# A change to a kernel

A Trainium2 kernel in Tile for eight cores. Each change is traced through the code before it is run; then its result is given, and at the end why.

## The inputs

From the reference program:

~~~python
kernel_name = 'mk_flamingo_gated_d1_seqx_r4_59e8da'
~~~

The reference program's inputs, by name, type and shape, before any split over the cores:

~~~text
x: bfloat16 [4, 512, 512]
fside_BxS2xS2_0: bfloat16 [4, 512, 512]
ctx_1024: bfloat16 [4, 512, 256]
g_xattn: bfloat16 [1]
g_ffn: bfloat16 [1]
L0_ffn_gate_w: bfloat16 [16, 512]
L0_ffn_w_gate: bfloat16 [16, 512, 352]
L0_ffn_w_up: bfloat16 [16, 512, 352]
L0_ffn_w_down: bfloat16 [16, 352, 512]
L0_ffn_ws_gate: bfloat16 [512, 704]
L0_ffn_ws_up: bfloat16 [512, 704]
L0_ffn_ws_down: bfloat16 [704, 512]
~~~

## The kernel

This version passes the check below. Parts that the changes do not touch are left out, as marked.

~~~python
import concourse.bass as bass
from concourse import mybir
from concourse.libnrt import ArmIdentity, get_dma_mask_from_physical
F32 = mybir.dt.float32
BF = mybir.dt.bfloat16
F16 = mybir.dt.float16
I32 = mybir.dt.int32
U32 = mybir.dt.uint32
ALU = mybir.AluOpType
AF = mybir.ActivationFunctionType
AX = mybir.AxisListType
E = mybir.EngineType
GROUPS = [list(range(8))]
CORES = ("core_a", "core_b", "hbm")
PAIRS = ("core_a", "core_b")
EPS = 1e-6
LN_EPS = 1e-5
MAGIC = 1536.0
BIG = 2048.0
ROWS = 2304
MCH = [(0, 128), (128, 128), (256, 96)]
SCH = [(0, 128), (128, 128), (256, 128), (384, 128), (512, 128), (640, 64)]
def input_shard_spec():
    return {
        "x": (PAIRS, "hbm", None),
        "fside_BxS2xS2_0": (PAIRS, None, None),
        "ctx_1024": (PAIRS, None, None),
        "L0_ffn_w_gate": (CORES, None, None),
        "L0_ffn_w_up": (CORES, None, None),
        "L0_ffn_w_down": (CORES, None, None),
    }
def kernel(tc, ins, outs):
    nc = tc.nc
    V, S, G, T = nc.vector, nc.scalar, nc.gpsimd, nc.tensor
# ... lines 35 to 37 left out
    def after(ins_, *events):
        for e in events:
            tc.add_manual_dep(
                ins_.ins, e.ins.name,
                mybir.DependencyInfo(mybir.DependencyClass.Sync, mybir.DependencyReason.DATA),
                reason="load order",
            )
        return ins_
# ... lines 46 to 53 left out
    ):
        def st(shape, dt=F32, name=None, pool=None, **k):
            return (pool or sp).tile(shape, dt, name=name, **k)
        def ps(shape, dt=F32):
            return pp.tile(shape, dt, name="ps", tag="ps")
        def fl(t):
            return t[:].rearrange("p a b -> p (a b)")
        pid = nc.partition_id()
        x_sb = st([128, 2, 512], BF, "x_sb", wp)
        for j in range(2):
            nc.sync.dma_start(out=x_sb[:, j], in_=x_in[0, j * 128:(j + 1) * 128])
        w_sb = st([128, 4, 512], BF, "w_sb", wp)
        for c in range(2):
            nc.sync.dma_start(out=w_sb[:, 2 * c:2 * c + 2], in_=w_in[0, 256 * c:256 * c + 256].rearrange("(c p) d -> p c d", p=128))
        dw_sb = st([128, 4, 256], BF, "dw_sb", wp)
        gw_sb = st([16, 512], BF, "gw_sb", wp)
        nc.sync.dma_start(out=gw_sb[:], in_=ins["L0_ffn_gate_w"][:, :])
        gx_sb = st([128, 2], BF, "gx_sb", wp)
        nc.sync.dma_start(out=gx_sb[:, 0:1], in_=ins["g_xattn"][:].rearrange("(o k) -> o k", o=1).broadcast_to([128, 1]))
        nc.sync.dma_start(out=gx_sb[:, 1:2], in_=ins["g_ffn"][:].rearrange("(o k) -> o k", o=1).broadcast_to([128, 1]))
        par = pid % 2
        spp = nc.sync.partition_id()
        for o in range(2):
            at = ((spp + o) % 2) * 128
            nc.sync.dma_start(out=dw_sb[:, :, o * 128:o * 128 + 128], in_=dw_in[0].rearrange("(c p) i -> p c i", p=128)[:, :, bass.ds(at, 128)])
        xg = nc.dram_tensor("xg", [2560, 512], BF)
        wt = nc.dram_tensor("wt", [2560, 16], F16)
        yp = nc.dram_tensor("yp", [ROWS, 512], BF)
        e255d = nc.dram_tensor("e255d", [16, 512], BF)
        amx_all = st([128, 8, 8], F32, "amx_all")
        ama_all = st([128, 8, 3], F32, "ama_all")
        wq = st([128, 2, 514], F32, "wq")
        m_all = st([128, 8, 32], F16, "m_all")
        parts = [st([128, 8, 256], BF, f"parts{q}") for q in range(4)]
        fin_all = [st([128, 8, 256], BF, f"fin_all{q}") for q in range(4)]
        zero = st([128, 1024], BF, "zero", cp)
        V.memset(zero[:, 0:512], 0.0)
        lneps = st([128, 1], F32, "lneps", cp)
        V.memset(lneps[:], LN_EPS)
        warm = st([128, 1], F32, "warm", cp)
        def table(f):
            S.activation(warm[:], lneps[:], f)
        table(AF.Sqrt)
        iota_i = st([128, 128], I32, "iota_i", cp)
        G.iota(iota_i[:], pattern=[[1, 128]], base=0, channel_multiplier=0)
        col_i = st([128, 1], I32, "col_i", cp)
        G.iota(col_i[:], pattern=[[0, 1]], base=0, channel_multiplier=1)
        iota_f = st([128, 128], F32, "iota_f", cp)
        V.tensor_copy(iota_f[:], iota_i[:])
        col = st([128, 1], F32, "col", cp)
        V.tensor_copy(col[:], col_i[:])
        id32 = st([128, 128], F32, "id32", cp)
        V.tensor_scalar(out=id32[:], in0=iota_f[:], scalar1=col[:], scalar2=None, op0=ALU.is_equal)
        idb = st([128, 128], BF, "idb", cp)
        V.tensor_copy(idb[:], id32[:])
        id16 = st([128, 128], F16, "id16", cp)
        S.copy(id16[:], id32[:])
        hot = fp.tile([128, 512], F32, name="hot")
        def heat(n, cols=512):
            for _ in range(n):
                T.matmul(hot[:, 0:cols], zero[:, 0:128], zero[:, 0:cols], start=True, stop=True)
        heat(6)
        cc_ctx = tc.collective(
            replica_groups=GROUPS, sems=16,
            shared_outs=[amx_all[:], ama_all[:], wq[:], xg[:, :], wt[:, :], m_all[:], e255d[:, :]]
            + [t[:] for t in parts] + [t[:] for t in fin_all],
        )
        with cc_ctx as cc:
            sems = cc.sems
            def send(i, dst, src, **kind):
                return cc.remote_dma_broadcast_einops(dst, src, remote_sem=sems[i], **kind)
            def bcast(i, dst, src, **kind):
                inc = send(i, dst, src, **kind)
                return cc.wait_inc(sems[i], inc, acquire=[dst])
            def stats(src, j, mv):
                b6 = rp.tile([128, 6], F32, name="b6")
                V.bn_stats(out=b6[:], in_=src)
                V.bn_aggr(out=mv[:, j], in_=b6[:])
            def rowbc(colt, n, b=None, lo=0):
                b = b or ps([128, n, 128])
                for c in range(n):
                    T.transpose(b[:, lo + c], colt[:, lo + c:lo + c + 1].broadcast_to([128, 128]), id32[:])
                return b
# ... lines 137 to 158 left out
            def iota_part(i):
                G.tensor_scalar(out=iotaL[:, 32 * i:32 * i + 32], in0=iota_i[:, 32 * i:32 * i + 32].unsqueeze(2).broadcast_to([128, 32, 16]), scalar1=-BIG, scalar2=None, op0=ALU.add)
            iota_part(0)
            mv = st([128, 2, 2], F32, "mv")
            sd = st([128, 2], F32, "sd")
            rs = st([128, 2], F32, "rs")
# ... lines 165 to 168 left out
            for j in range(2):
                stats(x_sb[:, j], j, mv)
                S.activation(sd[:, j:j + 1], mv[:, j, 1:2], AF.Sqrt, bias=lneps[:])
            pT = []
            for j in range(2):
                V.reciprocal(rs[:, j:j + 1], sd[:, j:j + 1])
                V.tensor_scalar(out=xn[:, j], in0=x_sb[:, j], scalar1=mv[:, j, 0:1], scalar2=rs[:, j:j + 1], op0=ALU.subtract, op1=ALU.mult)
                p = ps([128, 4, 128])
                for c in range(4):
                    T.transpose(p[:, c], xn[:, j, c * 128:(c + 1) * 128], id32[:])
                pT.append(p)
            heat(4)
            for c in range(2):
                S.activation(aw[:, 2 * c:2 * c + 2], w_sb[:, 2 * c:2 * c + 2], AF.Abs)
            ta = st([128, 2, 512], BF, "ta")
            V.tensor_tensor(out=ta[:, 0], in0=aw[:, 0], in1=aw[:, 1], op=ALU.max)
            V.tensor_reduce(out=amx[:, 0], in_=pT[0][:], axis=AX.X, op=ALU.max, apply_absolute_value=True)
            V.tensor_reduce(out=amx[:, 1], in_=pT[1][:], axis=AX.X, op=ALU.max, apply_absolute_value=True)
            got1 = bcast(0, amx_all[:], fl(amx), repeat="R p f -> S p R f")
            G.memset(zero[:, 512:1024], 0.0)
            iota_part(1)
            iota_part(2)
            for j in range(2):
                S.activation(ax[:, j], xn[:, j], AF.Abs)
            t1w = st([128, 512], BF, "t1w")
            V.tensor_tensor(out=ta[:, 1], in0=aw[:, 2], in1=aw[:, 3], op=ALU.max)
            V.tensor_tensor(out=t1w[:], in0=ta[:, 0], in1=ta[:, 1], op=ALU.max)
            def colmax_t(t, n):
                p = ps([128, n, 128], BF)
                for c in range(n):
                    T.transpose(p[:, c], t[:, c * 128:(c + 1) * 128], idb[:])
                return p
            def colmax(p, n, name):
                m = st([128, n], F32, name + "m")
                V.tensor_reduce(out=m[:], in_=p[:], axis=AX.X, op=ALU.max, apply_absolute_value=True)
                m1 = st([128, n], F32, name + "m1")
                V.tensor_scalar(out=m1[:], in0=m[:], scalar1=EPS, scalar2=None, op0=ALU.max)
                r = st([128, n], F32, name + "r")
                V.reciprocal(r[:], m1[:])
                return r
            gwc = st([16, 512], F32, "gwc", cp)
            gsum = st([16, 1], F32, "gsum", cp)
            gmean = st([16, 1], F32, "gmean", cp)
            gwT = st([128, 4, 16], F32, "gwT", cp)
            cp_ = colmax_t(t1w, 4)
            gjunk = st([16, 512], BF, "gjunk", cp)
            S.activation(gjunk[:], gw_sb[:], AF.Copy, accum_out=gsum[:])
            pm1 = st([128, 4], F32, "pm1")
            V.tensor_reduce(out=pm1[:], in_=amx_all[:, bass.ds((pid // 2) * 2, 2)].rearrange("p r (j c) -> p c r j", c=4), axis=AX.XY, op=ALU.max)
            wr = colmax(cp_, 4, "cw")
            dwT = st([128, 2, 512], BF, "dwT")
# ... lines 220 to 226 left out
            def cd_max(o):
                V.tensor_reduce(out=cdm[:, o:o + 1], in_=dwT[:, o], axis=AX.X, op=ALU.max, apply_absolute_value=True)
# ... lines 229 to 235 left out
            def load_expert(k, got=None):
                a = st([128, 4, 352], BF, f"wg{k}", wp)
                ld = nc.sync.dma_start(out=a[:], in_=ins["L0_ffn_w_gate"][k].rearrange("(c p) i -> p c i", p=128))
                if got is not None:
                    after(ld, got)
                b = st([128, 4, 352], BF, f"wu{k}", wp)
                nc.sync.dma_start(out=b[:], in_=ins["L0_ffn_w_up"][k].rearrange("(c p) i -> p c i", p=128))
                c = st([128, 3, 512], BF, f"wd{k}", wp)
                nc.sync.dma_start(out=c[:, 0:2], in_=ins["L0_ffn_w_down"][k, 0:256].rearrange("(c p) h -> p c h", p=128))
                nc.sync.dma_start(out=c[0:96, 2], in_=ins["L0_ffn_w_down"][k, 256:352])
                wg.append(a); wu.append(b); wd.append(c)
            load_expert(0)
            def smooth(mx, n, wr, name):
                pm = mx
                q = st([128, n], F32, name + "q")
                V.scalar_tensor_tensor(out=q[:], in0=pm[:], scalar=EPS, in1=wr[:], op0=ALU.max, op1=ALU.mult)
                s = st([128, n], F32, name + "s")
                S.activation(s[:], q[:], AF.Sqrt)
                s2 = st([128, n], F32, name + "s2")
                V.tensor_scalar(out=s2[:], in0=s[:], scalar1=EPS, scalar2=None, op0=ALU.max)
                r = st([128, n], F32, name + "r")
                V.reciprocal(r[:], s2[:])
                return s2, r
# ... lines 259 to 266 left out
            def scales(rm, sc, inv):
                V.tensor_scalar(out=sc, in0=rm, scalar1=EPS, scalar2=1.0 / 127.0, op0=ALU.max, op1=ALU.mult)
                V.reciprocal(inv, sc)
            def rowmax(mag, row, acc, n):
                junk = rp.tile([128, n], BF, name=f"junk{n}")
                V.tensor_tensor_reduce(out=junk[:], in0=mag, in1=row, scale=1.0, scalar=0.0, op0=ALU.mult, op1=ALU.max, accum_out=acc)
            def quant(src, inv, nk, eng=None):
                q = rp.tile([128, nk * 128], F16, name=f"q{nk}{eng is V}")
                if eng is V:
                    V.tensor_scalar(out=q[:], in0=src, scalar1=inv, scalar2=MAGIC, op0=ALU.mult, op1=ALU.add)
                else:
                    S.activation(q[:], src, AF.Copy, scale=inv, bias=MAGIC)
                p = ps([128, nk, 128], F16)
                for k in range(nk):
                    T.transpose(p[:, k], q[:, k * 128:(k + 1) * 128], id16[:])
                return p
            def evac(eng, dst, p):
                if eng is S:
                    S.activation(dst, p[:], AF.Copy, bias=-MAGIC)
                else:
                    V.tensor_scalar(out=dst, in0=p[:], scalar1=-MAGIC, scalar2=None, op0=ALU.add)
# ... lines 288 to 301 left out
            def mine(t, i):
                return t[:, bass.ds(par + 2 * i, 1)].rearrange("p o d -> p (o d)")
            def w_max(i):
                rowmax(mine(aw, i), fl(sb), w1_(wm, i), 512)
            def x_max(j):
                rowmax(ax[:, j], fl(rb), w1_(xm, j), 512)
            def sc_(rm, sc):
                V.tensor_scalar(out=sc, in0=rm, scalar1=EPS, scalar2=1.0 / 127.0, op0=ALU.max, op1=ALU.mult)
# ... lines 310 to 331 left out
            for arm in tc.SwitchCoreId([E.Pool], n=128):
# ... lines 333 to 336 left out
                cc.remote_dma(wq[:, 1], wq[:, 0], remote_sem=sems[4], pid=to.pnc, routing_id=to.rid, dma_engine_mask=mask)
                gotp = cc.wait_inc(sems[4], bin(back).count("1"), acquire=[wq[:, 1]])
            xscb_p = rowbc(xsc, 2)
            xscb = st([128, 256], F32, "xscb")
# ... lines 341 to 368 left out
            def hid(o, i):
                V.scalar_tensor_tensor(out=hs[:, o, i], in0=hp[o, i][:], scalar=w1_(scales_of(o), i), in1=xscb[:], op0=ALU.mult, op1=ALU.mult)
                if i == 0:
                    S.activation(sg[:, o], hs[:, o, 0], AF.Silu)
            def unit(o):
                V.tensor_tensor(out=aT[:, o], in0=sg[:, o], in1=hs[:, o, 1], op=ALU.mult)
            def unit_max(o):
                V.tensor_reduce(out=ama[:, o:o + 1], in_=aT[:, o], axis=AX.X, op=ALU.max, apply_absolute_value=True)
# ... lines 377 to 386 left out
            for c in range(4):
                T.transpose(pg[:, c], gwc[:, c * 128:(c + 1) * 128], id32[0:16, 0:16])
            got2 = bcast(1, ama_all[:], ama[:], repeat="R p f -> S p R f")
            xT = xs[:, 0].bitcast(BF).rearrange("p (j c q) -> p j c q", j=2, c=4)
            pxT = ps([128, 2, 4, 128], BF)
            for j in range(2):
                for c in range(4):
                    T.transpose(pxT[:, j, c], x_sb[:, j, c * 128:(c + 1) * 128], idb[:])
            table(AF.Sqrt)
            S.copy(gwT[:], pg[:])
            S.copy(xT, pxT[:])
            tmp3 = st([128, 4, 16], F32, "tmp3")
            def split3(eng, src, pieces, n):
                t = tmp3[:, 0:n]
                eng.tensor_copy(pieces[:, :, 0], src[:])
                eng.tensor_tensor(out=t, in0=src[:], in1=pieces[:, :, 0], op=ALU.subtract)
                eng.tensor_copy(pieces[:, :, 1], t)
                eng.tensor_tensor(out=pieces[:, :, 2], in0=t, in1=pieces[:, :, 1], op=ALU.subtract)
            def sum3(out_, p):
                V.tensor_reduce(out=out_[:], in_=p[:].rearrange("p a s e -> p a e s"), axis=AX.X, op=ALU.add)
            gw3 = st([128, 4, 3, 16], BF, "gw3")
            split3(G, gwT, gw3, 4)
            lgx_p = ps([128, 2, 3, 16])
            heat(11)
            fl2 = st([128, 2], F32, "fl2")
            V.scalar_tensor_tensor(out=fl2[:], in0=ama[:, 0:2], scalar=EPS, in1=dr[:], op0=ALU.max, op1=ALU.mult)
            V.tensor_scalar(out=fl2[:], in0=fl2[:], scalar1=EPS * EPS, scalar2=None, op0=ALU.max)
            load_expert(1, gotp)
            wsd = st([128, 6, 512], BF, "wsd", wp)
            after(nc.sync.dma_start(out=wsd[:, 0:5], in_=ins["L0_ffn_ws_down"][0:640].rearrange("(c p) h -> p c h", p=128)), got2)
            nc.sync.dma_start(out=wsd[0:64, 5], in_=ins["L0_ffn_ws_down"][640:704])
            nc.sync.dma_start(out=xg[1024:1280].rearrange("(p j) d -> p (j d)", j=2), in_=zero[:, 0:1024])
            nc.sync.dma_start(out=wt[1024:1280].rearrange("(p j) d -> p (j d)", j=2), in_=zero[:, 0:32].bitcast(F16))
            yz = yp[:, :].rearrange("(q p j) d -> p q (j d)", p=128, j=2)
            def zero_rows(q0, q1):
                return nc.sync.dma_start(out=yz[:, q0:q1], in_=zero[:, 0:1024].unsqueeze(1).broadcast_to([128, q1 - q0, 1024]))
            zero_rows(0, 5)
            pair = (pid // 2) * 2 + (pid + 1) % 2
            q3 = st([128, 2], F32, "q3")
            V.tensor_tensor(out=q3[:], in0=ama_all[:, bass.ds(pair, 1), 1:3].rearrange("p o c -> p (o c)"), in1=dr[:], op=ALU.mult)
            V.tensor_tensor(out=q3[:], in0=q3[:], in1=fl2[:], op=ALU.max)
            s3 = st([128, 2], F32, "s3")
            S.activation(s3[:], q3[:], AF.Sqrt)
            r3 = st([128, 2], F32, "r3")
            V.reciprocal(r3[:], s3[:])
            asT = st([128, 2, 256], F32, "asT")
            dm = st([128, 4], F32, "dm")
            am = st([128, 2], F32, "am")
            dsc = st([128, 4], F32, "dsc")
            dinv = st([128, 4], F32, "dinv")
            asc = st([128, 2], F32, "asc")
            ainv = st([128, 2], F32, "ainv")
            dst = st([128, 4], F32, "dst")
            dqT = st([128, 2, 512], BF, "dqT")
            aqT = st([128, 2, 256], BF, "aqT")
            def ds_mul(eng, o, half):
                cs = slice(256 * half, 256 * half + 256)
                if eng is S:
                    S.activation(ws[:, o, cs], dwT[:, o, cs], AF.Copy, scale=s3[:, o:o + 1])
                else:
                    V.tensor_scalar(out=ws[:, o, cs], in0=dwT[:, o, cs], scalar1=s3[:, o:o + 1], scalar2=None, op0=ALU.mult)
            def rows(src, b):
                p = ps([128, 2, 256])
                for c in range(2):
                    for o in range(2):
                        T.transpose(p[:, c, o * 128:(o + 1) * 128], src[:, o, 256 * b + c * 128:256 * b + c * 128 + 128], id32[:])
                return p
            qd = st([128, 4, 256], F16, "qd")
            qb = ws[:, 0].bitcast(BF).rearrange("p (a b) -> p a b", a=4)
            def quant_pair(p, inv, dst_, engs, ev, at=None):
                q = [rp.tile([128, 256], F16, name=f"qd{engs[c] is V}")[:] if at is None else qd[:, at + c] for c in range(2)]
# ... lines 458 to 468 left out
            def ints(c):
                V.tensor_scalar(out=qb[:, c], in0=qd[:, c], scalar1=-MAGIC, scalar2=None, op0=ALU.add)
            def row_max(p, m):
                V.tensor_reduce(out=m, in_=p[:], axis=AX.X, op=ALU.max, apply_absolute_value=True)
# ... lines 473 to 498 left out
            dscb_p = rowbc(dst, 4)
            dscb = st([128, 512], F32, "dscb")
            te0 = quant_pair(pd0, dinv[:, 0:2], dqT[:, :, 0:256], (S, S), V, 0)
            te1 = quant_pair(pd1, dinv[:, 2:4], dqT[:, :, 256:512], (S, S), V, 2)
            sc_(am[:], asc[:])
            sum3(lgx, lgx_p)
            V.reciprocal(ainv[:], asc[:])
            ints(0)
            ta_ = quant_pair(pa_, ainv, aqT[:], (S, V), V)
# ... lines 508 to 510 left out
            evac(S, dqT[:, :, 0:256], te0)
            S.copy(dscb[:], fl(dscb_p))
            gs_ = st([128, 4, 16], F32, "gs_")
            gs3 = st([128, 4, 3, 16], BF, "gs3")
            gp = ps([128, 2, 3, 16])
            gq = st([128, 2, 16], F32, "gq")
            gq3 = st([128, 2, 3, 16], BF, "gq3")
            G.tensor_tensor(out=gs_[:], in0=gwT[:], in1=dst[:].unsqueeze(2).broadcast_to([128, 4, 16]), op=ALU.mult)
            split3(G, gs_, gs3, 4)
            for k in range(2):
                for c in range(4):
                    T.matmul(gp[:, k].rearrange("p s e -> p (s e)"), qb[:, c, k * 128:(k + 1) * 128], gs3[:, c].rearrange("p s e -> p (s e)"), start=(c == 0), stop=(c == 3))
            evac(V, dqT[:, :, 256:512], te1)
            evac(V, aqT[:], ta_)
            sum3(gq, gp)
            split3(V, gq, gq3, 2)
            x1 = st([128, 2, 512], F32, "x1")
            m8 = st([128, 2, 8], F32, "m8")
            i8 = st([128, 2, 8], U32, "i8")
            mv2 = st([128, 2, 2], F32, "mv2")
            sd2 = st([128, 2], F32, "sd2")
            rs2 = st([128, 2], F32, "rs2")
            nb = st([128, 2], F32, "nb")
            nrs = st([128, 2], F32, "nrs")
            xb = st([128, 2, 512], BF, "xb")
            t1 = st([128, 2, 512], F32, "t1")
            yp_ = []
            for j in range(2):
                y = ps([128, 512])
                for k in range(2):
                    T.matmul(y[:], aqT[:, k, j * 128:(j + 1) * 128], dqT[:, k], start=(k == 0), stop=(k == 1))
                yp_.append(y)
            hiT = st([128, 4, 256], BF, "hiT")
            o12 = st([128, 2, 2, 16], F32, "o12")
            own = st([128, 2, 16], F16, "own")
            lg = st([128, 2, 16], F32, "lg")
            b6 = st([128, 6], F32, "b6x")
            S.activation(t1[:, 1], yp_[1][:], AF.Copy, scale=asc[:, 1:2])
            G.tensor_tensor(out=t1[:, 1], in0=t1[:, 1], in1=dscb[:], op=ALU.mult)
            V.scalar_tensor_tensor(out=t1[:, 0], in0=yp_[0][:], scalar=asc[:, 0:1], in1=dscb[:], op0=ALU.mult, op1=ALU.mult)
            lg2 = ps([128, 2, 3, 16])
            for j in range(2):
                for k in range(2):
                    T.matmul(lg2[:, j].rearrange("p s e -> p (s e)"), aqT[:, k, j * 128:(j + 1) * 128], gq3[:, k].rearrange("p s e -> p (s e)"), start=(k == 0), stop=(k == 1))
            heat(6)
            V.tensor_tensor(out=x1[:, 0], in0=t1[:, 0], in1=x_sb[:, 0], op=ALU.add)
            sum3(lg, lg2)
            V.bn_stats(out=b6[:], in_=x1[:, 0])
            V.scalar_tensor_tensor(out=lg[:, 0], in0=lg[:, 0], scalar=asc[:, 0:1], in1=lgx[:, 0], op0=ALU.mult, op1=ALU.add)
            V.bn_aggr(out=mv2[:, 0], in_=b6[:])
            V.scalar_tensor_tensor(out=lg[:, 1], in0=lg[:, 1], scalar=asc[:, 1:2], in1=lgx[:, 1], op0=ALU.mult, op1=ALU.add)
            for j in range(2):
                V.max(out=m8[:, j], in_=lg[:, j])
            G.tensor_tensor(out=x1[:, 1], in0=t1[:, 1], in1=x_sb[:, 1], op=ALU.add)
            heat(6)
            z = st([128, 2], F32, "z")
            e2 = st([128, 2, 2], F32, "e2")
            def gather_x(j, lo=0, hi=512):
                return send(3, xg[1280 * j:1280 * j + 1024, lo:hi].rearrange("(r p) d -> r p d", r=8), xb[:, j, lo:hi], repeat="R p f -> S R p f", local_sem=sems[14])
            S.activation(sd2[:, 0:1], mv2[:, 0, 1:2], AF.Sqrt, bias=lneps[:])
            V.reciprocal(rs2[:, 0:1], sd2[:, 0:1])
            V.tensor_scalar(out=xb[:, 0], in0=x1[:, 0], scalar1=mv2[:, 0, 0:1], scalar2=rs2[:, 0:1], op0=ALU.subtract, op1=ALU.mult)
            inc = gather_x(0, 0, 256)
            for j in range(2):
                V.max_index(out=i8[:, j], in_max=m8[:, j], in_values=lg[:, j])
            for e in range(2):
                V.tensor_tensor(out=o12[:, e], in0=iota_f[:, 0:16].unsqueeze(1).broadcast_to([128, 2, 16]), in1=i8[:, :, e:e + 1].broadcast_to([128, 2, 16]), op=ALU.is_equal)
            V.tensor_tensor(out=own[:], in0=o12[:, 0], in1=o12[:, 1], op=ALU.add)
            bcast(2, m_all[:], fl(own), repeat="R p f -> S p R f")
            inc += gather_x(0, 256, 512)
            sum1 = st([128, 2], F32, "sum1")
            nmean = st([128, 1], F32, "nmean")
            S.activation(t1[:, 1], x1[:, 1], AF.Copy, accum_out=sum1[:, 0:1])
            S.activation(nmean[:], sum1[:, 0:1], AF.Copy, scale=-1.0 / 512.0)
            S.activation(t1[:, 1], x1[:, 1], AF.Square, bias=nmean[:], accum_out=sum1[:, 1:2])
            S.activation(sd2[:, 1:2], sum1[:, 1:2], AF.Sqrt, bias=lneps[:], scale=1.0 / 512.0)
            Mk = st([128, 2, 16], F16, "Mk")
            Mkf = fl(Mk)
            cnt = st([32, 1], F16, "cnt")
            ge = st([128, 2, 16], F32, "ge")
            lo = st([128, 2, 16], F16, "lo")
            heat(5)
            R = st([128, 2, 16, 2], F16, "R")
            L = st([128, 2, 128, 16], F16, "L")
            idx = st([128, 2, 2], U32, "idx")
            row = st([128, 2, 2], U32, "row")
            spare = st([128, 2, 2], F32, "spare")
            xe = st([128, 2, 2, 512], BF, "xe")
            xw = st([128, 2, 2, 16], F16, "xw")
            table(AF.Exp)
            V.reciprocal(rs2[:, 1:2], sd2[:, 1:2])
            V.tensor_scalar(out=xb[:, 1], in0=x1[:, 1], scalar1=nmean[:], scalar2=rs2[:, 1:2], op0=ALU.add, op1=ALU.mult)
            inc += gather_x(1)
            heat(2)
            pxb = []
            for j in range(2):
                p = ps([128, 4, 128], BF)
                for c in range(4):
                    T.transpose(p[:, c], xb[:, j, c * 128:(c + 1) * 128], idb[:])
                pxb.append(p)
                heat(1)
            V.tensor_scalar(out=nrs[:], in0=rs2[:], scalar1=-1.0, scalar2=None, op0=ALU.mult)
            V.tensor_copy(Mk[:].rearrange("p k (r j) -> p k r j", j=2),
                          m_all[:].rearrange("p r (j e) -> p r j e", j=2)[:, :, :, bass.ds(pid * 2, 2)].rearrange("p r j k -> p k r j"))
            pcnt = ps([32, 1])
            T.matmul(pcnt[:], Mkf, ones[:, 0:1], start=True, stop=True)
            pos = ps([128, 2, 16])
            T.matmul(fl(pos), utri[:], Mkf, start=True, stop=False)
            T.matmul(fl(pos), nbig[:], Mkf, start=False, stop=False)
            V.tensor_tensor(out=nb[:], in0=m8[:, :, 0], in1=nrs[:], op=ALU.mult)
            V.tensor_copy(cnt[:], pcnt[:])
            T.matmul(fl(pos), cnt[:].broadcast_to([32, 128]), ut32[:], start=False, stop=True)
            heat(2)
            V.tensor_scalar(out=ge[:], in0=pos[:], scalar1=128.0 - BIG, scalar2=None, op0=ALU.is_ge)
            V.scalar_tensor_tensor(out=lo[:], in0=ge[:], scalar=-128.0, in1=pos[:], op0=ALU.mult, op1=ALU.add)
            G.tensor_tensor(out=R[:, :, :, 1], in0=vc[:].unsqueeze(1).broadcast_to([128, 2, 16]), in1=ge[:], op=ALU.mult)
            G.tensor_tensor(out=R[:, :, :, 0], in0=vc[:].unsqueeze(1).broadcast_to([128, 2, 16]), in1=R[:, :, :, 1], op=ALU.subtract)
            for j in range(2):
                hc = S.copy(hiT[:, :, j * 128:(j + 1) * 128], pxb[j][:])
                if j == 0:
                    after(zero_rows(5, 7), hc)
            for j in range(2):
                ex = rp.tile([128, 16], F32, name="ex")
                S.activation(ex[:], lg[:, j], AF.Exp, bias=nb[:, j:j + 1], scale=rs2[:, j:j + 1], accum_out=z[:, j:j + 1])
                S.activation(e2[:, j], m8[:, j, 0:2], AF.Exp, bias=nb[:, j:j + 1], scale=rs2[:, j:j + 1])
            table(AF.Silu)
            pi_ = ps([128, 2, 32, 2])
            pi = [pi_[:, k] for k in range(2)]
            def slots(k, i):
                V.tensor_tensor(out=L[:, k, :, i:i + 8], in0=iotaL[:, :, i:i + 8], in1=lo[:, k, i:i + 8].unsqueeze(1).broadcast_to([128, 128, 8]), op=ALU.is_equal)
            last_gather = [None]
            def locate(k):
                for i in range(16):
                    T.matmul(pi[k], L[:, k, :, i], R[:, k, i].unsqueeze(1).broadcast_to([128, 32, 2]), start=(i == 0), stop=(i == 15))
            def index(k):
                V.tensor_scalar(out=idx[:, k], in0=pi[k][:, 0], scalar1=1024.0, scalar2=None, op0=ALU.add)
            def rows(k):
                V.scalar_tensor_tensor(out=spare[:, k], in0=pi[k][:, 0], scalar=0.0, in1=dump[:], op0=ALU.is_equal, op1=ALU.mult)
                V.scalar_tensor_tensor(out=row[:, k], in0=pi[k][:, 0], scalar=1024.0, in1=spare[:, k], op0=ALU.add, op1=ALU.add)
            def gather(k):
                for hh in range(2):
                    last_gather[0] = G.indirect_dma_start(out=xe[:, k, hh], out_offset=None, in_=xg[:, :],
                                         in_offset=bass.IndirectOffsetOnAxis(ap=idx[:, k, hh:hh + 1], axis=0))
            aS = st([128, 6, 256], BF, "aS")
            def up_mm(wt, xT, o, n):
                p = ps([128, 256])
                for k in range(4):
                    T.matmul(p[0:n], wt[:, k, o:o + n], xT[:, k], start=(k == 0), stop=(k == 3))
                return p
            def up_act(dst, pgt, put, n):
                gs = rp.tile([128, 256], F32, name="gs")
                S.activation(gs[0:n], pgt[0:n], AF.Silu)
                V.tensor_tensor(out=dst, in0=gs[0:n], in1=put[0:n], op=ALU.mult)
            def up_piece(wt_g, wt_u, xT, dst, o, n):
                up_act(dst, up_mm(wt_g, xT, o, n), up_mm(wt_u, xT, o, n), n)
            def shared(m):
                o, n = SCH[m]
                up_piece(wsg, wsu, hiT, aS[0:n, m], o, n)
            def weigh(k):
                for hh in (1, 0):
                    G.indirect_dma_start(out=xw[:, k, hh], out_offset=None, in_=wt[:, :],
                                         in_offset=bass.IndirectOffsetOnAxis(ap=idx[:, k, hh:hh + 1], axis=0))
# ... lines 673 to 683 left out
            up_act(aS[:, 0], sg0, su0, 128)
            cc.wait_inc(sems[3], inc, acquire=[xg[:, :]])
            gather(0)
            rz = st([128, 2], F32, "rz")
            V.reciprocal(rz[:], z[:])
            ew = st([128, 2, 2], F32, "ew")
            w12 = st([128, 2, 2, 16], F32, "w12")
            wown = st([128, 2, 16], F16, "wown")
            V.tensor_tensor(out=ew[:], in0=e2[:], in1=rz[:].unsqueeze(2).broadcast_to([128, 2, 2]), op=ALU.mult)
            for e in range(2):
                V.tensor_tensor(out=w12[:, e], in0=o12[:, e], in1=ew[:, :, e:e + 1].broadcast_to([128, 2, 16]), op=ALU.mult)
            V.tensor_tensor(out=wown[:], in0=w12[:, 0], in1=w12[:, 1], op=ALU.add)
            index(1)
            incw = send(15, wt[:, :].rearrange("(j q) d -> j q d", j=2)[:, 0:1024].rearrange("j (r p) d -> r p j d", r=8), wown[:], repeat="R p j f -> S R p j f")
            gather(1)
            after(zero_rows(7, 9), last_gather[0])
            cc.wait_inc(sems[15], incw, acquire=[wt[:, :]])
            for k in range(2):
                weigh(k)
            up_act(aS[:, 1], sg1, su1, 128)
            for k in range(2):
                rows(k)
            shared(2)
            sg3 = up_mm(wsg, hiT, 384, 128)
            xeT = st([128, 2, 4, 256], BF, "xeT")
            aE = st([128, 2, 3, 256], BF, "aE")
            eo = st([128, 2, 2, 512], BF, "eo")
            e255 = st([128, 2, 512], BF, "e255")
            wsl = st([128, 2, 2], F32, "wsl")
            def turn(k, hh, eng):
                p = ps([128, 4, 128], BF)
                for c in range(4):
                    T.transpose(p[:, c], xe[:, k, hh, c * 128:(c + 1) * 128], idb[:])
                if eng is S:
                    S.copy(xeT[:, k, :, hh * 128:(hh + 1) * 128], p[:])
                else:
                    V.tensor_copy(xeT[:, k, :, hh * 128:(hh + 1) * 128], p[:])
            def slot_w(k):
                V.tensor_copy(wsl[:, k], xw[:, k, :, bass.ds(pid * 2 + k, 1)])
            def gate_up(k, m):
                o, n = MCH[m]
                up_piece(wg[k], wu[k], xeT[:, k], aE[0:n, k, m], o, n)
            def down_e(k, hh):
                p = ps([128, 512])
                for m, (o, n) in enumerate(MCH):
                    T.matmul(p[:], aE[0:n, k, m, hh * 128:(hh + 1) * 128], wd[k][0:n, m], start=(m == 0), stop=(m == 2))
                if hh:
                    S.activation(eo[:, k, 1], p[:], AF.Copy, scale=wsl[:, k, 1:2])
                else:
                    V.tensor_scalar(out=eo[:, k, 0], in0=p[:], scalar1=wsl[:, k, 0:1], scalar2=None, op0=ALU.mult)
                return p
            def scatter(k):
                prev = None
                for hh in (1, 0):
                    sc = G.indirect_dma_start(out=yp[:, :], out_offset=bass.IndirectOffsetOnAxis(ap=row[:, k, hh:hh + 1], axis=0),
                                              in_=eo[:, k, hh], in_offset=None, **({"compute_op": ALU.add} if k == 1 else {}))
                    if prev is not None:
                        tc.declare_no_dep(sc.ins, prev.ins, reason="rows of one expert are distinct")
                    prev = sc
            def half_mm(p, w, o, n, hh, x=0):
                t = slice(hh * 128, hh * 128 + 128)
                for k in range(4):
                    T.matmul(p[0:n, t], w[:, k, o:o + n], xeT[:, x, k, t], start=(k == 0), stop=(k == 3))
# ... lines 747 to 772 left out
            g2, u2, s2b = ps([128, 256]), ps([128, 256]), st([128, 256], F32, "s2b")
            def part(hh, *ms):
                for m in ms:
                    o, n = MCH[m]
                    for c in range(2):
                        T.matmul(pB[hh, c][:], aE[0:n, 1, m, hh * 128:(hh + 1) * 128], wd[1][0:n, m, c * 256:(c + 1) * 256], start=(m == 0), stop=(m == 2))
            def act2(hh):
                t = slice(hh * 128, hh * 128 + 128)
                S.activation(s2b[0:n2, t], g2[0:n2, t], AF.Silu)
            def mul2(hh):
                t = slice(hh * 128, hh * 128 + 128)
                V.tensor_tensor(out=aE[0:n2, 1, 2, t], in0=s2b[0:n2, t], in1=u2[0:n2, t], op=ALU.mult)
            def scaled(hh):
                S.activation(eo[:, 1, hh, 0:256], pB[hh, 0][:], AF.Copy, scale=wsl[:, 1, hh:hh + 1])
                V.tensor_scalar(out=eo[:, 1, hh, 256:512], in0=pB[hh, 1][:], scalar1=wsl[:, 1, hh:hh + 1], scalar2=None, op0=ALU.mult)
# ... lines 788 to 822 left out
            def exchange(q):
                j, h = quarters[q]
                return send(6 + q, parts[q][:], yp[1280 * j:1280 * j + 1024, 256 * h:256 * h + 256], rearrange="R (S p) f -> S p R f", local_sem=sems[14])
            inc6 = [exchange(q) for q in range(3)] + [None]
            cc.wait_inc(sems[5], inc5, acquire=[e255d[:, :]])
            e255s = st([16, 512], BF, "e255s")
            nc.sync.dma_start(out=e255s[:], in_=e255d[:, :])
            fin = [ps([128, 256]) for q in range(4)]
            def down(q):
                j, h = quarters[q]
                cs = slice(256 * h, 256 * h + 256)
                for m, (o, n) in enumerate(SCH):
                    T.matmul(fin[q][:], aS[0:n, m, j * 128:(j + 1) * 128], wsd[0:n, m, cs], start=(m == 0), stop=False)
            def late(q):
                j, h = quarters[q]
                T.matmul(fin[q][:], wvT[:, j], e255s[:, 256 * h:256 * h + 256], start=False, stop=False)
# ... lines 839 to 847 left out
            def combine(q):
                j, h = quarters[q]
                cc.wait_inc(sems[6 + q], inc6[q], acquire=[parts[q][:]])
                for r in range(8):
                    T.matmul(fin[q][:], idb[:], parts[q][:, r], start=False, stop=(r == 7))
                V.scalar_tensor_tensor(out=fin_all[q][:, 0], in0=fin[q][:], scalar=tg[:, 1:2], in1=x1[:, j, 256 * h:256 * h + 256], op0=ALU.mult, op1=ALU.add)
            def deliver(qs, then=None):
                for arm in tc.SwitchCoreId([E.Pool, E.SP], n=128):
                    me = arm.logical % 8
                    base = arm.logical - me
                    dst0 = ArmIdentity(phys[base], n=128).pa
                    if then is not None and not me:
                        inc6[then] = exchange(then)
                    for q in qs:
                        j, h = quarters[q]
                        if me:
                            mask = get_dma_mask_from_physical(arm.pa.phys, dst0.phys)
                            cc.remote_dma(fin_all[q][:, me], fin_all[q][:, 0], remote_sem=sems[10 + q], pid=dst0.pnc, routing_id=dst0.rid, dma_engine_mask=mask)
                        else:
                            tot = sum(bin(get_dma_mask_from_physical(ArmIdentity(phys[base + i], n=128).pa.phys, arm.pa.phys)).count("1") for i in range(1, 8))
                            cc.wait_inc(sems[10 + q], tot, acquire=[fin_all[q][:]])
                            nc.sync.dma_start(out=out[:].rearrange("b (r j p) d -> j p (b r) d", r=2, j=2)[j, :, :, 256 * h:256 * h + 256], in_=fin_all[q][:])
                    if then is not None and me:
                        inc6[then] = exchange(then)
            combine(0)
            deliver([0], then=3)
            combine(1)
            down(3)
            late(3)
            combine(2)
            combine(3)
            deliver([1, 2, 3])
            cc.wait_inc(sems[14], 7 * G.remote_dma_broadcast_local_sem_inc, acquire_for_writing=[yp[:, :], xb[:]], block_collective=True)
~~~

## The check

Each version is built for the chip and then run in the instruction-level simulator with its race detector on. The run must end, and the outputs must be finite and agree with the reference within bounds. A version can fail by a data race, a semaphore race, a deadlock, NaN or inf, wrong values, a read of memory that it has not written, or a refusal by the build. The simulator fills memory that was never written with NaN and refuses most reads of bytes that still belong to an earlier tile. Tile gives a tile its slot at its first write; tiles of one tag take their slots in the order in which the code first writes them, while other ready work may be reordered; a deadlock over slots is found when the kernel is built. The race detector takes semaphore waits and drains, with what follows from them, as order. Queue order serves between TensorE's matmuls and transposes, except in the row-tile case below; on another engine it does not order a compute instruction's write after an earlier compute instruction's read, whatever the distance. It also counts as data races, when nothing orders them, two engines on one PSUM bank and 32-partition quadrant, reads included; two matmuls from different row tiles of one tiling mode into one bank and quadrant; and two Pool instructions in which different Q7 cores both read or both write the same 16 partitions, the cores being counted from each operand's start partition. A wait on an engine's compute instruction covers its earlier compute instructions. Most reads of SBUF or PSUM bytes last written under another tensor's name are refused, padding included.

## Change 1, to the kernel above

~~~diff
--- before.py
+++ after.py
@@ -76,7 +76,7 @@
         for o in range(2):
             at = ((spp + o) % 2) * 128
             nc.sync.dma_start(out=dw_sb[:, :, o * 128:o * 128 + 128], in_=dw_in[0].rearrange("(c p) i -> p c i", p=128)[:, :, bass.ds(at, 128)])
-        xg = nc.dram_tensor("xg", [2560, 512], BF)
+        xg = nc.dram_tensor("xg", [2560, 528], BF)
         wt = nc.dram_tensor("wt", [2560, 16], F16)
         yp = nc.dram_tensor("yp", [ROWS, 512], BF)
         e255d = nc.dram_tensor("e255d", [16, 512], BF)
@@ -86,7 +86,7 @@
         m_all = st([128, 8, 32], F16, "m_all")
         parts = [st([128, 8, 256], BF, f"parts{q}") for q in range(4)]
         fin_all = [st([128, 8, 256], BF, f"fin_all{q}") for q in range(4)]
-        zero = st([128, 1024], BF, "zero", cp)
+        zero = st([128, 1056], BF, "zero", cp)
         V.memset(zero[:, 0:512], 0.0)
         lneps = st([128, 1], F32, "lneps", cp)
         V.memset(lneps[:], LN_EPS)
@@ -185,7 +185,7 @@
             V.tensor_reduce(out=amx[:, 0], in_=pT[0][:], axis=AX.X, op=ALU.max, apply_absolute_value=True)
             V.tensor_reduce(out=amx[:, 1], in_=pT[1][:], axis=AX.X, op=ALU.max, apply_absolute_value=True)
             got1 = bcast(0, amx_all[:], fl(amx), repeat="R p f -> S p R f")
-            G.memset(zero[:, 512:1024], 0.0)
+            G.memset(zero[:, 512:1056], 0.0)
             iota_part(1)
             iota_part(2)
             for j in range(2):
@@ -415,7 +415,7 @@
             wsd = st([128, 6, 512], BF, "wsd", wp)
             after(nc.sync.dma_start(out=wsd[:, 0:5], in_=ins["L0_ffn_ws_down"][0:640].rearrange("(c p) h -> p c h", p=128)), got2)
             nc.sync.dma_start(out=wsd[0:64, 5], in_=ins["L0_ffn_ws_down"][640:704])
-            nc.sync.dma_start(out=xg[1024:1280].rearrange("(p j) d -> p (j d)", j=2), in_=zero[:, 0:1024])
+            nc.sync.dma_start(out=xg[1024:1280].rearrange("(p j) d -> p (j d)", j=2), in_=zero[:])
             nc.sync.dma_start(out=wt[1024:1280].rearrange("(p j) d -> p (j d)", j=2), in_=zero[:, 0:32].bitcast(F16))
             yz = yp[:, :].rearrange("(q p j) d -> p q (j d)", p=128, j=2)
             def zero_rows(q0, q1):
@@ -523,16 +523,20 @@
             evac(V, dqT[:, :, 256:512], te1)
             evac(V, aqT[:], ta_)
             sum3(gq, gp)
-            split3(V, gq, gq3, 2)
+            split3(G, gq, gq3, 2)
             x1 = st([128, 2, 512], F32, "x1")
             m8 = st([128, 2, 8], F32, "m8")
             i8 = st([128, 2, 8], U32, "i8")
-            mv2 = st([128, 2, 2], F32, "mv2")
             sd2 = st([128, 2], F32, "sd2")
-            rs2 = st([128, 2], F32, "rs2")
+            rs2 = st([128, 2, 1], F32, "rs2")
             nb = st([128, 2], F32, "nb")
             nrs = st([128, 2], F32, "nrs")
             xb = st([128, 2, 512], BF, "xb")
+            xcb = st([128, 2, 512], BF, "xcb")
+            sq = st([128, 2, 512], BF, "sq")
+            sum1 = st([128, 2], F32, "sum1")
+            mean = st([128, 2], F32, "mean")
+            var = st([128, 2], F32, "var")
             t1 = st([128, 2, 512], F32, "t1")
             yp_ = []
             for j in range(2):
@@ -544,33 +548,29 @@
             o12 = st([128, 2, 2, 16], F32, "o12")
             own = st([128, 2, 16], F16, "own")
             lg = st([128, 2, 16], F32, "lg")
-            b6 = st([128, 6], F32, "b6x")
+            z = st([128, 2], F32, "z")
+            e2 = st([128, 2, 2], F32, "e2")
+            def centered(j):
+                V.tensor_scalar(out=mean[:, j:j + 1], in0=sum1[:, j:j + 1], scalar1=1.0 / 512.0, scalar2=mv[:, j, 0:1], op0=ALU.mult, op1=ALU.add)
+                V.scalar_tensor_tensor(out=xcb[:, j], in0=t1[:, j], scalar=mean[:, j:j + 1], in1=x_sb[:, j], op0=ALU.subtract, op1=ALU.add)
+            def gather_x(j, lo=0, hi=512):
+                return send(3, xg[1280 * j:1280 * j + 1024, lo:hi].rearrange("(r p) d -> r p d", r=8), xcb[:, j, lo:hi], repeat="R p f -> S R p f", local_sem=sems[14])
+            V.scalar_tensor_tensor(out=t1[:, 0], in0=yp_[0][:], scalar=asc[:, 0:1], in1=dscb[:], op0=ALU.mult, op1=ALU.mult, accum_out=sum1[:, 0:1])
             S.activation(t1[:, 1], yp_[1][:], AF.Copy, scale=asc[:, 1:2])
-            G.tensor_tensor(out=t1[:, 1], in0=t1[:, 1], in1=dscb[:], op=ALU.mult)
-            V.scalar_tensor_tensor(out=t1[:, 0], in0=yp_[0][:], scalar=asc[:, 0:1], in1=dscb[:], op0=ALU.mult, op1=ALU.mult)
             lg2 = ps([128, 2, 3, 16])
             for j in range(2):
                 for k in range(2):
                     T.matmul(lg2[:, j].rearrange("p s e -> p (s e)"), aqT[:, k, j * 128:(j + 1) * 128], gq3[:, k].rearrange("p s e -> p (s e)"), start=(k == 0), stop=(k == 1))
             heat(6)
-            V.tensor_tensor(out=x1[:, 0], in0=t1[:, 0], in1=x_sb[:, 0], op=ALU.add)
+            centered(0)
+            inc = gather_x(0, 0, 256)
+            G.tensor_tensor(out=t1[:, 1], in0=t1[:, 1], in1=dscb[:], op=ALU.mult)
+            S.activation(sq[:, 0], xcb[:, 0], AF.Square, accum_out=var[:, 0:1])
             sum3(lg, lg2)
-            V.bn_stats(out=b6[:], in_=x1[:, 0])
-            V.scalar_tensor_tensor(out=lg[:, 0], in0=lg[:, 0], scalar=asc[:, 0:1], in1=lgx[:, 0], op0=ALU.mult, op1=ALU.add)
-            V.bn_aggr(out=mv2[:, 0], in_=b6[:])
-            V.scalar_tensor_tensor(out=lg[:, 1], in0=lg[:, 1], scalar=asc[:, 1:2], in1=lgx[:, 1], op0=ALU.mult, op1=ALU.add)
+            for j in range(2):
+                V.scalar_tensor_tensor(out=lg[:, j], in0=lg[:, j], scalar=asc[:, j:j + 1], in1=lgx[:, j], op0=ALU.mult, op1=ALU.add)
             for j in range(2):
                 V.max(out=m8[:, j], in_=lg[:, j])
-            G.tensor_tensor(out=x1[:, 1], in0=t1[:, 1], in1=x_sb[:, 1], op=ALU.add)
-            heat(6)
-            z = st([128, 2], F32, "z")
-            e2 = st([128, 2, 2], F32, "e2")
-            def gather_x(j, lo=0, hi=512):
-                return send(3, xg[1280 * j:1280 * j + 1024, lo:hi].rearrange("(r p) d -> r p d", r=8), xb[:, j, lo:hi], repeat="R p f -> S R p f", local_sem=sems[14])
-            S.activation(sd2[:, 0:1], mv2[:, 0, 1:2], AF.Sqrt, bias=lneps[:])
-            V.reciprocal(rs2[:, 0:1], sd2[:, 0:1])
-            V.tensor_scalar(out=xb[:, 0], in0=x1[:, 0], scalar1=mv2[:, 0, 0:1], scalar2=rs2[:, 0:1], op0=ALU.subtract, op1=ALU.mult)
-            inc = gather_x(0, 0, 256)
             for j in range(2):
                 V.max_index(out=i8[:, j], in_max=m8[:, j], in_values=lg[:, j])
             for e in range(2):
@@ -578,12 +578,13 @@
             V.tensor_tensor(out=own[:], in0=o12[:, 0], in1=o12[:, 1], op=ALU.add)
             bcast(2, m_all[:], fl(own), repeat="R p f -> S p R f")
             inc += gather_x(0, 256, 512)
-            sum1 = st([128, 2], F32, "sum1")
-            nmean = st([128, 1], F32, "nmean")
-            S.activation(t1[:, 1], x1[:, 1], AF.Copy, accum_out=sum1[:, 0:1])
-            S.activation(nmean[:], sum1[:, 0:1], AF.Copy, scale=-1.0 / 512.0)
-            S.activation(t1[:, 1], x1[:, 1], AF.Square, bias=nmean[:], accum_out=sum1[:, 1:2])
-            S.activation(sd2[:, 1:2], sum1[:, 1:2], AF.Sqrt, bias=lneps[:], scale=1.0 / 512.0)
+            S.activation(sq[:, 1], t1[:, 1], AF.Copy, accum_out=sum1[:, 1:2])
+            centered(1)
+            inc += gather_x(1, 0, 256)
+            S.activation(sq[:, 1], xcb[:, 1], AF.Square, accum_out=var[:, 1:2])
+            S.activation(sd2[:], var[:], AF.Sqrt, bias=lneps[:], scale=1.0 / 512.0)
+            G.tensor_tensor(out=x1[:, 0], in0=t1[:, 0], in1=x_sb[:, 0], op=ALU.add)
+            heat(6)
             Mk = st([128, 2, 16], F16, "Mk")
             Mkf = fl(Mk)
             cnt = st([32, 1], F16, "cnt")
@@ -595,44 +596,45 @@
             idx = st([128, 2, 2], U32, "idx")
             row = st([128, 2, 2], U32, "row")
             spare = st([128, 2, 2], F32, "spare")
-            xe = st([128, 2, 2, 512], BF, "xe")
+            xe = st([128, 2, 2, 528], BF, "xe")
             xw = st([128, 2, 2, 16], F16, "xw")
             table(AF.Exp)
-            V.reciprocal(rs2[:, 1:2], sd2[:, 1:2])
-            V.tensor_scalar(out=xb[:, 1], in0=x1[:, 1], scalar1=nmean[:], scalar2=rs2[:, 1:2], op0=ALU.add, op1=ALU.mult)
-            inc += gather_x(1)
-            heat(2)
-            pxb = []
-            for j in range(2):
-                p = ps([128, 4, 128], BF)
-                for c in range(4):
-                    T.transpose(p[:, c], xb[:, j, c * 128:(c + 1) * 128], idb[:])
-                pxb.append(p)
-                heat(1)
-            V.tensor_scalar(out=nrs[:], in0=rs2[:], scalar1=-1.0, scalar2=None, op0=ALU.mult)
             V.tensor_copy(Mk[:].rearrange("p k (r j) -> p k r j", j=2),
                           m_all[:].rearrange("p r (j e) -> p r j e", j=2)[:, :, :, bass.ds(pid * 2, 2)].rearrange("p r j k -> p k r j"))
+            V.reciprocal(rs2[:, :, 0], sd2[:])
+            inc += send(3, xg[:, 512:514].rearrange("(j q) d -> j q d", j=2)[:, 0:1024].rearrange("j (r p) d -> r p j d", r=8), rs2[:].bitcast(BF), repeat="R p j f -> S R p j f")
+            inc += gather_x(1, 256, 512)
             pcnt = ps([32, 1])
             T.matmul(pcnt[:], Mkf, ones[:, 0:1], start=True, stop=True)
             pos = ps([128, 2, 16])
             T.matmul(fl(pos), utri[:], Mkf, start=True, stop=False)
             T.matmul(fl(pos), nbig[:], Mkf, start=False, stop=False)
+            V.tensor_copy(cnt[:], pcnt[:])
+            for j in range(2):
+                V.tensor_scalar(out=xb[:, j], in0=xcb[:, j], scalar1=rs2[:, j], scalar2=None, op0=ALU.mult)
+            V.tensor_scalar(out=nrs[:], in0=rs2[:, :, 0], scalar1=-1.0, scalar2=None, op0=ALU.mult)
             V.tensor_tensor(out=nb[:], in0=m8[:, :, 0], in1=nrs[:], op=ALU.mult)
-            V.tensor_copy(cnt[:], pcnt[:])
             T.matmul(fl(pos), cnt[:].broadcast_to([32, 128]), ut32[:], start=False, stop=True)
+            pxb = []
+            for j in range(2):
+                p = ps([128, 4, 128], BF)
+                for c in range(4):
+                    T.transpose(p[:, c], xb[:, j, c * 128:(c + 1) * 128], idb[:])
+                pxb.append(p)
             heat(2)
             V.tensor_scalar(out=ge[:], in0=pos[:], scalar1=128.0 - BIG, scalar2=None, op0=ALU.is_ge)
             V.scalar_tensor_tensor(out=lo[:], in0=ge[:], scalar=-128.0, in1=pos[:], op0=ALU.mult, op1=ALU.add)
             G.tensor_tensor(out=R[:, :, :, 1], in0=vc[:].unsqueeze(1).broadcast_to([128, 2, 16]), in1=ge[:], op=ALU.mult)
             G.tensor_tensor(out=R[:, :, :, 0], in0=vc[:].unsqueeze(1).broadcast_to([128, 2, 16]), in1=R[:, :, :, 1], op=ALU.subtract)
+            G.tensor_tensor(out=x1[:, 1], in0=t1[:, 1], in1=x_sb[:, 1], op=ALU.add)
             for j in range(2):
                 hc = S.copy(hiT[:, :, j * 128:(j + 1) * 128], pxb[j][:])
                 if j == 0:
                     after(zero_rows(5, 7), hc)
             for j in range(2):
                 ex = rp.tile([128, 16], F32, name="ex")
-                S.activation(ex[:], lg[:, j], AF.Exp, bias=nb[:, j:j + 1], scale=rs2[:, j:j + 1], accum_out=z[:, j:j + 1])
-                S.activation(e2[:, j], m8[:, j, 0:2], AF.Exp, bias=nb[:, j:j + 1], scale=rs2[:, j:j + 1])
+                S.activation(ex[:], lg[:, j], AF.Exp, bias=nb[:, j:j + 1], scale=rs2[:, j], accum_out=z[:, j:j + 1])
+                S.activation(e2[:, j], m8[:, j, 0:2], AF.Exp, bias=nb[:, j:j + 1], scale=rs2[:, j])
             table(AF.Silu)
             pi_ = ps([128, 2, 32, 2])
             pi = [pi_[:, k] for k in range(2)]
@@ -711,6 +713,7 @@
             e255 = st([128, 2, 512], BF, "e255")
             wsl = st([128, 2, 2], F32, "wsl")
             def turn(k, hh, eng):
+                V.tensor_scalar(out=xe[:, k, hh, 0:512], in0=xe[:, k, hh, 0:512], scalar1=xe[:, k, hh, 512:514].bitcast(F32), scalar2=None, op0=ALU.mult)
                 p = ps([128, 4, 128], BF)
                 for c in range(4):
                     T.transpose(p[:, c], xe[:, k, hh, c * 128:(c + 1) * 128], idb[:])
@@ -877,4 +880,4 @@
             combine(2)
             combine(3)
             deliver([1, 2, 3])
-            cc.wait_inc(sems[14], 7 * G.remote_dma_broadcast_local_sem_inc, acquire_for_writing=[yp[:, :], xb[:]], block_collective=True)
+            cc.wait_inc(sems[14], 8 * G.remote_dma_broadcast_local_sem_inc, acquire_for_writing=[yp[:, :], xcb[:]], block_collective=True)
~~~

### Trace

1. Hunks in order.
- `xg` grows to [2560, 528]; `zero` grows to 1056 columns, and its memset and the write to xg rows 1024..1279 grow with it.
- The third `split3` moves to G. `mv2` goes, `rs2` becomes [128, 2, 1], and `xcb`, `sq`, `sum1`, `mean`, `var` appear.
- Block 0 statistics become `accum_out` plus `centered`. `gather_x` sends `xcb`, and x1 is computed on G.
- Block 1 is rewritten and its gather split. `xe` grows to 528 columns.
- `rs2` goes to xg columns 512:514. `xb` and `pxb` move after pcnt/pos.
- `turn` scales xe. The last wait on `sems[14]` goes from 7 to 8 and acquires xcb.

2. Zero rows. 256 rows × 528 under `(p j) d -> p (j d)`, j=2, give [128, 1056], which matches `zero[:]`. Columns 0:512 come from the V memset and 512:1056 from `G.memset(zero[:, 512:1056], 0.0)`. The yp zeroing still uses 0:1024. This closes: xg rows 1024..1279 are zero in all 528 columns.

3. Is `split3(G, gq, gq3, 2)` legal? gq is an SBUF tile; gp in PSUM is read only by `sum3(gq, gp)` on V. G touches gq, tmp3 and gq3, all SBUF and all starting at partition 0, so each Q7 core keeps its own partitions. `tmp3` was used by the earlier G split; Tile tracks that reuse. No PSUM operand reaches G.

4. Arithmetic. `sum1[:, 0:1]` is to be the sum of t1[:,0], and mean = sum1/512 + `mv[:, j, 0:1]`, the mean of x_sb from `stats`. Then xcb = (t1 − mean) + x_sb = x1 − mean(x1). The variance is the sum of squares over 512, with LN_EPS as bias: `S.activation(sd2[:], var[:], AF.Sqrt, bias=lneps[:], scale=1.0 / 512.0)`. rs2 is its reciprocal. xb = xcb·rs2 gains one bf16 rounding. Routing uses lg, not xb, so top-2 does not move with that rounding. That V's scalar_tensor_tensor accumulates by add is not printed; no finding rests on it.

5. Is t1 still intact for the x1 adds? The old block wrote junk into t1[:,1]; the new one writes junk into `sq`. For block 1: S writes t1[:,1], G multiplies in place, S copies it to sq with a sum, V reads it in `centered(1)`, and G adds it into x1[:,1]. Nothing rewrites t1 between. x1[:,0] is likewise formed before `combine`. Closed.

6. `rs2` views. `rs2[:].bitcast(BF)` is [128, 2, 2]; the destination `xg[:, 512:514]` split by j, rows 0:1024, gives r=8, p=128, j=2, d=2. Shapes agree with the `R p j f` pattern used for wown. `scale=rs2[:, j]` is [128, 1]. `rs2[:, :, 0]` is [128, 2], matching nrs. Legal.

7. Semaphores. sems[3]: sends are gather 0 lo, gather 0 hi, gather 1 lo, rs2, gather 1 hi; each return is added to `inc`, and one wait asks for the whole sum. No partial wait can be met by a different increment. sems[14]: four x sends plus four exchanges make 8, against three plus four before. The rs2 send has no local_sem, as incw has none; rs2 is not rewritten afterwards. xcb, the new source, is also not rewritten and is acquired at the end.

8. PSUM slots. First writes are now y0, y1, lg2, pcnt, pos, pxb0, pxb1. The set pxb0, pxb1, pcnt, pos was already live together before. No cycle appears among the printed lines.

9. `turn`. The scalar `xe[:, k, hh, 512:514].bitcast(F32)` starts at byte 1024 of a 1056-byte row; both are multiples of 4, so the Trainium skill's SBUF rule on element-aligned starts holds. The in-place output has exactly the input's addresses 0:512 and does not overlap the scalar. The transposes that read it come later and Tile orders them. Lines 747 to 772 are left out, so other uses of xe are not judged.

10. Who writes every byte of xg that `gather` reads? `in_=xg[:, :]` with `out=xe[:, k, hh]` of [128, 528] makes each indexed row a 1056-byte read. Token rows of block 0 are 0..1023: `gather_x` writes columns 0:256 and 256:512, and the rs2 send writes 512:514. Block 1 rows 1280..2303 get the same columns. Columns 514:528 of these rows, 14 bf16 or 28 bytes, have no writer: the zero DMA covers only rows 1024..1279, and `nc.dram_tensor("xg", [2560, 528], BF)` does not fill.

11. Is that read reached? For k=0, hh=0, `in_offset` uses idx[:, 0, 0]; a filled slot names a token row, an empty one row 1024. Row 5, say, delivers columns 0:514 written and 514:528 as fill NaN. k=0, hh=1 and k=1 do the same. Every filled slot hits it on every schedule. In the kernel before, a row had 512 columns, all sent, so this read is new.

12. Does anything close it? Compute reads only 0:512 and 512:514 of xe, so the NaN does not reach an output. But the check counts a read of memory not written as a failure, and the DMA itself is that read. Waiting on sems[3] with `acquire=[xg[:, :]]` orders the named bytes but does not write them. Whether a DMA that merely copies fill is caught is the one point left open; the Trainium skill does not say.

13. Forecast. Sums, semaphores, slots and aliases close. What remains is the first `gather(0)` reading the 28 unwritten tail bytes of each token row, certain on all schedules if the simulator objects to a copied fill. If it does not, the version should pass, since no compute operand covers the tail. The read of never-written memory is the likelier outcome.

Verdict before the run: it reads memory that it has not written, or goes out of bounds (chance of passing: 43 in 100).

### Result

The version produced NaN or inf.

~~~text
concourse.bass_interp.WorkerFailure: Worker process crashed during simulation: 1 (exit code 1), 7 (exit code 1)
Worker 1 raised bass_rust.NonfiniteError: rs2_895 has 3 nan elements, 0.5859375%
(The other workers' errors are in this exception's `raised`, and on stderr.)
~~~

## Trying a fix

Worker 1 reports 3 NaN elements in `rs2_895`, 0.5859375%, which makes 512 elements; worker 7 also crashed, its text not shown. As F32, `rs2` holds only 256, so the reader is the send of `rs2[:].bitcast(BF)`. `V.reciprocal` writes finite floats, but the lower 16 bits of each are mantissa bits, and some pass for a bf16 NaN. That send's line set it off; step 6 checked only shapes. A repair must supply finite bf16 values: rounded `rs2` plus its rounded remainder, added into F32 in `turn`. An integer view of the send alone would leave the same bits for `gather` to read from bf16 `xg`. Step 10's unwritten columns 514:528 are mended too, by sending a zeroed 16-column tail.

~~~diff
--- before.py
+++ after.py
@@ -538,4 +538,6 @@
             mean = st([128, 2], F32, "mean")
             var = st([128, 2], F32, "var")
+            rtail = st([128, 2, 16], BF, "rtail")
+            V.memset(rtail[:], 0.0)
             t1 = st([128, 2, 512], F32, "t1")
             yp_ = []
@@ -603,5 +605,7 @@
                           m_all[:].rearrange("p r (j e) -> p r j e", j=2)[:, :, :, bass.ds(pid * 2, 2)].rearrange("p r j k -> p k r j"))
             V.reciprocal(rs2[:, :, 0], sd2[:])
-            inc += send(3, xg[:, 512:514].rearrange("(j q) d -> j q d", j=2)[:, 0:1024].rearrange("j (r p) d -> r p j d", r=8), rs2[:].bitcast(BF), repeat="R p j f -> S R p j f")
+            V.tensor_copy(rtail[:, :, 0], rs2[:, :, 0])
+            V.tensor_tensor(out=rtail[:, :, 1], in0=rs2[:, :, 0], in1=rtail[:, :, 0], op=ALU.subtract)
+            inc += send(3, xg[:, 512:528].rearrange("(j q) d -> j q d", j=2)[:, 0:1024].rearrange("j (r p) d -> r p j d", r=8), rtail[:], repeat="R p j f -> S R p j f")
             inc += gather_x(1, 256, 512)
             pcnt = ps([32, 1])
@@ -713,6 +717,8 @@
             e255 = st([128, 2, 512], BF, "e255")
             wsl = st([128, 2, 2], F32, "wsl")
+            rsx = st([128, 2, 2], F32, "rsx")
             def turn(k, hh, eng):
-                V.tensor_scalar(out=xe[:, k, hh, 0:512], in0=xe[:, k, hh, 0:512], scalar1=xe[:, k, hh, 512:514].bitcast(F32), scalar2=None, op0=ALU.mult)
+                V.tensor_tensor(out=rsx[:, k, hh:hh + 1], in0=xe[:, k, hh, 512:513], in1=xe[:, k, hh, 513:514], op=ALU.add)
+                V.tensor_scalar(out=xe[:, k, hh, 0:512], in0=xe[:, k, hh, 0:512], scalar1=rsx[:, k, hh:hh + 1], scalar2=None, op0=ALU.mult)
                 p = ps([128, 4, 128], BF)
                 for c in range(4):
~~~

Both bf16 pieces are finite and restore the scale to about 16 bits; every token row of `xg` now has all 528 columns written, and row 1024 stays zero. The send keeps its slot and its returned count, and its source has the shape of `wown[:]`. Two tiles add 96 bytes per partition, which should fit. What remains is what the crash may have hidden: the sum behind `accum_out` on `scalar_tensor_tensor`, and uses of `xe` in left-out lines. Chance of passing: 76 in 100.

The patched version passed the check.

The run confirms that finite bf16 pieces and a written tail pass, in the simulator and not on a chip. The patch removes the NaN patterns from the send, but gives up the exact fp32 scale in `turn`, sends 16 columns instead of 2, and adds work on V. The try's "must supply finite bf16 values" is too strict: a separate F32 tensor for the scales would need no bf16 view either, though no run shown tries it. The tail hunk, not tested alone, is unproven as a need.

## Why change 1 failed

The rule, taken from the message's element count, is that the simulator tests an operand in its viewed dtype. A lower half is a bf16 NaN in 254 of 65,536 patterns, about one expected among 256 values. Before the change `rs2` never left its core: `xb` carried values already scaled. On a chip an ordinary DMA with equal dtypes copies bytes, and `turn` would read them back as F32. The patch therefore meets a test of the simulator; the NaN patterns alone would not have spoiled the scales on a chip.

The trace in hindsight. The trace's forecast named another cause, an unwritten tail of `xg`; the run stopped earlier, on the send.

Step 6 had the line in hand and closed it with "Legal." on shapes alone; the view is refused for its values.

Step 13 is false in "If it does not, the version should pass": the send raises before any gather matters. Its "What remains is the first `gather(0)`" is false for the same reason.

Steps 10 and 11 count the tail correctly: 14 elements, 28 bytes, without a writer in the printed lines. The patched version writes it, so no run shows whether a gather of it is refused, and step 12's doubt stays open.

To carry over. When a change sends fp32 values through a bf16 view to share a buffer, check whether the simulator tests that view for NaN: the low mantissa halves can look like NaN. Finite bf16 pieces, added back in fp32, avoid it at the cost of some precision; the gather from the shared buffer needs the same check.
